# A change to a kernel

A Trainium2 kernel in raw Bass. Each change is traced through the code before it is run; then its result is given, and at the end why.

## The inputs

The reference program's inputs, by name, type and shape:

~~~text
x: float32 [1, 1024, 128]
ctx_1024: float32 [1, 6404, 128]
mask_1x1xSxS2_ik1: int32 [1, 1, 1024, 6404]
L0_attn_W_in: float32 [128, 4096]
L0_attn_b_in: float32 [4096]
L0_attn_W_out: float32 [1024, 128]
L0_attn_b_out: float32 [128]
L0_ffn_router_W: float32 [128, 8]
L0_ffn_router_b: float32 [8]
L0_ffn_W1: float32 [8, 128, 512]
L0_ffn_b1: float32 [8, 512]
L0_ffn_W2: float32 [8, 512, 128]
L0_ffn_b2: float32 [8, 128]
L1_attn_Wq: float32 [128, 1024]
L1_attn_Wk: float32 [128, 512]
L1_attn_Wv: float32 [128, 512]
L1_attn_Wo: float32 [1024, 128]
L1_xattn_Wv: float32 [8, 8]
L1_xattn_Wk: float32 [8, 8]
L1_xattn_Wq: float32 [8, 8]
L1_xattn_Wo: float32 [128, 128]
L1_xattn_bo: float32 [128]
L1_ffn_ln1_w: float32 [128]
L1_ffn_ln1_b: float32 [128]
L1_ffn_w_qkv: float32 [128, 384]
L1_ffn_w_proj: float32 [128, 128]
L1_ffn_ln2_w: float32 [128]
L1_ffn_ln2_b: float32 [128]
L1_ffn_gate_w: float32 [128, 8]
L1_ffn_gate_b: float32 [8]
L1_ffn_w1: float32 [8, 128, 512]
L1_ffn_w2: float32 [8, 512, 128]
~~~

## The kernel

This version passes the check below. Parts that the changes do not touch are left out, as marked.

~~~python
from contextlib import ExitStack, nullcontext
import numpy as np
import concourse.bass as bass
from concourse import mybir
from concourse.alu_op_type import AluOpType as ALU
F32 = mybir.dt.float32
BF16 = mybir.dt.bfloat16
I32 = mybir.dt.int32
ACT = mybir.ActivationFunctionType
AX = mybir.AxisListType
P = 128
T = 1024
HALF = 512
NT = T // P
KEYS = 6404
NC = -(-KEYS // P)
KPAD = NC * P
HEADS = 16
GROUPS = HEADS // 4
PAIRS = HEADS // 2
D0 = 64
D1 = 32
D8 = 8
# ... lines 24 to 30 left out
BOUND_LIMIT = 30.0
class Names:
    def __init__(self, nc, ctx, stage):
        self.nc, self.ctx, self.stage, self.sems = nc, ctx, stage, []
        ctx.callback(self.clear)
    def sem(self, name):
        self.sems.append(self.nc.alloc_semaphore(f"{self.stage}_{name}"))
        return self.sems[-1]
    def sb(self, name, shape, dt=F32):
        return self.ctx.enter_context(self.nc.sbuf_tensor(f"{self.stage}_{name}", shape, dt))
# ... lines 41 to 44 left out
                def _(pool):
                    self.nc.clear_and_free_semaphores(self.sems)
class Count:
    def __init__(self, eng, sem, base=0):
        self.eng, self.sem, self.base, self.n = eng, sem, base, 0
    def up(self, ins):
        ins.then_inc(self.sem, 1)
        self.n += 1
    def done(self):
        self.eng.wait_ge(self.sem, self.base + self.n)
def half(ap, h):
    return ap[:, h * HALF:(h + 1) * HALF]
# ... lines 57 to 66 left out
        Q = n.sb("Q", [P, 2, T])
        K = n.sb("K", [P, 2, T])
        sq = n.sb("sq", [P, 2, T])
        V = n.sb("V", [P, 2, NT, P])
# ... lines 71 to 75 left out
        rec = n.sb("rec", [P, T])
        wost = n.sb("wost", [P, 2, P])
        H = n.sb("H", [P, T])
        norms = n.sb("norms", [P, 34])
        rows = n.sb("rows", [P, 2])
        s_const, s_set = n.sem("const"), n.sem("set")
        s_w = [n.sem("w0"), n.sem("w1")]
# ... lines 83 to 85 left out
        s_dve = n.sem("dve")
# ... lines 87 to 90 left out
        s_pv = n.sem("pv")
# ... lines 92 to 314 left out
def layer_norm(nc, PS, name, onesd, resid, to, Y=None, bias=None, keep=None, also=None, scale=None, shift=None):
# ... lines 316 to 322 left out
        early = n.sb("early", [P, 1])
        s_set, s_z, s_mean, s_d, s_sq, s_var, s_ln, s_r, s_m, s_out = (
            n.sem(k) for k in ("set", "z", "mean", "d", "sq", "var", "ln", "r", "m", "out"))
# ... lines 326 to 355 left out
            def _(pe):
                for h in range(2):
                    if Y is not None:
                        pe.wait_ge(s_z, h + 1)
                    pe.matmul(PS[:, MEAN[h], :], onesd[:, :], half(src, h), start=True, stop=True).then_inc(s_mean, 1)
                for h in range(2):
                    pe.wait_ge(s_sq, h + 1)
                    pe.matmul(PS[:, VAR[h], :], onesd[:, :], half(sq, h), start=True, stop=True).then_inc(s_var, 1)
# ... lines 364 to 376 left out
def context_mlp(nc, PS, x, w, Y, cross):
    RING = 3
    STEPS = NC // RING
    W3 = RING * P
    assert NC % RING == 0 and STEPS == 2 * NT + 1 and Y == 6
    V, kmax, bad = cross["V"], cross["kmax"], cross["bad"]
# ... lines 383 to 386 left out
        W = n.sb("W", [P, 2 * P])
# ... lines 388 to 396 left out
        s_mask, s_looked, s_dve = n.sem("mask"), n.sem("looked"), n.sem("dve")
        s_w, s_c = n.sem("w"), [n.sem("c0"), n.sem("c1")]
# ... lines 399 to 403 left out
        s_rest = n.sem("rest")
        s_st = [n.sem("st0"), n.sem("st1")]
# ... lines 406 to 410 left out
        def flat(t):
            return t.rearrange("q a b -> q (a b)")
        with nc.Block() as block:
            @block.sync
            def _(sp):
                def load(i, b):
                    sp.wait_ge(s_out, 3 * i if not isinstance(i, int) or i else 1)
                    sp.dma_start(C[:, b, :, :], w["ctx"][bass.ds(RING * i, RING)].rearrange("c p f -> p c f")
                                 ).then_inc(s_c[b], 16)
                sp.dma_start(W[:, :], w["cross_w"][:, 0:2 * P]).then_inc(s_w, 16)
                steps(sp, load)
# ... lines 422 to 543 left out
def routed_mlp(nc, PS, name, x, ident, w, func, weighted):
    Y = (4, 6)
    with ExitStack() as ctx:
        n = Names(nc, ctx, name)
        W = n.sb("W", [P, 2, 2 * FF])
# ... lines 549 to 558 left out
        E = n.sb("E", [P, NT, EXPERTS])
        top = n.sb("top", [P, NT, 1])
        G = n.sb("G", [P, NT, EXPERTS])
        GT = n.sb("GT", [EXPERTS, T])
        s_small, s_w = n.sem("small"), [n.sem("w0"), n.sem("w1")]
        s_logits, s_dve, s_e, s_gates, s_gt, s_gtc = (n.sem(k) for k in ("logits", "dve", "e", "gates", "gt", "gtc"))
        s_h, s_a, s_y, s_comb = (n.sem(k) for k in ("h", "a", "y", "comb"))
        def flat(t):
            return t.rearrange("q a b -> q (a b)")
        with nc.Block() as block:
            @block.sync
            def _(sp):
                sp.dma_start(small[:, 0:320], w["small"]).then_inc(s_small, 16)
                for e in range(2):
                    sp.dma_start(W[:, e, :], w["experts"][e]).then_inc(s_w[e], 16)
                with sp.Fori(1, EXPERTS // 2) as i:
                    for k in range(2):
                        sp.wait_ge(s_y, (2 * i + k - 1) * FC + 2)
                        sp.dma_start(W[:, k, :], w["experts"][bass.ds(2 * i + k, 1)].rearrange("a p f -> (a p) f")
                                     ).then_inc(s_w[k], 16)
# ... lines 579 to 647 left out
            def _(dve):
# ... lines 649 to 667 left out
                gates = dve.tensor_tensor(G[:, :, :], L[:, :, :], top[:, :, :].to_broadcast(all8), ALU.is_equal)
                if weighted:
# ... lines 670 to 676 left out
                    gates = dve.tensor_tensor(G[:, :, :], G[:, :, :], top[:, :, :].to_broadcast(all8), ALU.mult)
# ... lines 678 to 693 left out
NARROW_BLOCKS = [[(i, j) for j in range(3) for i in range(3)]]
WIDE_BLOCKS = [[(0, 0), (0, 1), (1, 0)], [(1, 1), (0, 2), (2, 0)]]
def when(eng, flag, value):
    return nullcontext() if flag is None else eng.If(eng.value_load(flag[0:1, 0:1], min_val=0, max_val=1) == value)
def attention(nc, PS, name, w, wide, cus, scale, maxes, V, out, ident, identb, flag=None, early=None):
    d = D1 if wide else D8
    blocks = WIDE_BLOCKS if wide else NARROW_BLOCKS
    tiles = len(blocks)
    B = len(blocks[0]) * d
    EDGE = B // 32 * 32
# ... lines 704 to 709 left out
    NB = 3 if maxes else 2
    RING = 2 if maxes else 3
    UNROLL = 6
    with ExitStack() as ctx:
# ... lines 714 to 719 left out
        E = n.sb("E", [P, 2, 4, T])
        vst = n.sb("vst", [P, 2, per, 4, 32])
        ones = n.sb("ones", [P, 32])
        O = n.sb("O", [P, 1 if maxes else GROUPS, T])
# ... lines 724 to 728 left out
        s_set = [n.sem(f"set{b}") for b in range(NB)]
        s_vst = n.sem("vst")
# ... lines 731 to 733 left out
        s_s = n.sem("s")
        s_e = n.sem("e")
        s_pv = n.sem("pv")
        s_v = n.sem("v")
# ... lines 738 to 743 left out
        s_to = n.sem("to")
        s_ot = n.sem("ot")
        s_dve = n.sem("dve")
        def flat(t):
            return t.rearrange("q a b -> q (a b)")
# ... lines 749 to 770 left out
        with nc.Block() as block:
            @block.gpsimd
            def _(pool):
              with when(pool, flag, 1):
                if early is None:
                    for b in range(1, NB):
                        zero(pool, b)
# ... lines 778 to 935 left out
            def _(dve):
              with when(dve, flag, 1):
# ... lines 938 to 997 left out
                for sg in range(GROUPS * per):
# ... lines 999 to 1021 left out
                    else:
                        if g and maxes:
                            dve.wait_ge(s_to, 2 * g)
                        dve.wait_ge(s_pv, (sg + 1) * cus + 2)
                        dve.tensor_copy(O[:, 0 if maxes else g, :], flat(PS[:, 6:8, :])).then_inc(s_acc, 1)
                    if not wide and maxes:
                        divide(g)
                if wide:
                    for piece in range(8):
                        quotient(GROUPS * per - 1, piece)
# ... lines 1032 to 1043 stand in the diff
                    for t in range(NT):
                        last = pe.transpose(PS[:, 2 + t // 4, (t % 4) * P:(t % 4 + 1) * P], H[:, t, :], ident[:, :])
                    last.then_inc(s_t, 1)
                    pe.wait_ge(s_c, 1)
                for h in range(2):
                    for g in range(groups):
                        of = half(HT, h) if ident is not None else H[:, g, h * HALF:(h + 1) * HALF]
# ... lines 1051 to 1053 left out
            def _(dve):
                if ident is not None:
                    dve.wait_ge(s_t, 1)
                    dve.tensor_copy(HT[:, :], PS[:, 2:4, :].rearrange("q a b -> q (a b)")).then_inc(s_c, 1)
# ... lines 1058 to 1062 left out
        W = n.sb("W", [P, 2, 2 * P])
# ... lines 1064 to 1067 left out
        S = n.sb("S", [P, 2, T])
        R = n.sb("R", [P, 2, 2, T])
        parts = n.sb("parts", [P, 2, 3, T], BF16)
        s_w, s_v = [n.sem("w0"), n.sem("w1")], n.sem("v")
        s_eo, s_ta = n.sem("eo"), n.sem("ta")
        s_vals, s_prod, s_wo = n.sem("vals"), n.sem("prod"), n.sem("wo")
        s_left = [n.sem(f"left{r}") for r in range(3)]
        s_part = [n.sem(f"part{r}") for r in range(3)]
        s_st = [n.sem("st0"), n.sem("st1")]
        def flat(t):
            return t.rearrange("q a b -> q (a b)")
        with nc.Block() as block:
            @block.sync
            def _(sp):
                sp.dma_start(wv[:, :], w["wv"]).then_inc(s_v, 16)
                sp.dma_start(wo2[:, :, :], w["wo2"]).then_inc(s_v, 16)
                for o in range(OPS):
                    b = o % 2
                    if o >= 2:
                        sp.wait_ge(s_ta, 2 * (o - 1))
                    sp.dma_start(W[:, b, :], w["weq"][o]).then_inc(s_w[b], 16)
                    sp.dma_start(C[:, b, :, :], w["tables"][o]).then_inc(s_w[b], 16)
# ... lines 1090 to 1164 left out
def plain_operands(nc, PS, name, x, weights, q, k, V, wproj):
    with ExitStack() as ctx:
        n = Names(nc, ctx, name)
        R = n.sb("R", [P, 2, 3, T])
        parts = n.sb("parts", [P, 2, 3, T], BF16)
        W = n.sb("W", [P, 3 * P])
        s_w, s_qk, s_act, s_rest, s_v, s_vals, s_st = (n.sem(t) for t in ("w", "qk", "act", "rest", "v", "vals", "st"))
        with nc.Block() as block:
            @block.sync
            def _(sp):
                sp.dma_start(W[:, :], weights[:, 0:3 * P]).then_inc(s_w, 16)
                sp.dma_start(wproj[:, :], weights[:, 3 * P:4 * P]).then_inc(s_w, 16)
                for o, to in enumerate((q, k)):
                    sp.wait_ge(s_act, 3 * o + 3)
                    sp.dma_start(to.rearrange("r f t -> f r t"), parts[:, o, :, :]).then_inc(s_st, 16)
                sp.wait_ge(s_st, 32)
            @block.tensor
            def _(pe):
                pe.wait_ge(s_w, 32)
                for o in range(2):
                    for h in range(2):
                        last = pe.matmul(PS[:, 2 * o + h, :], W[:, o * P:(o + 1) * P], half(x, h), start=True, stop=True)
                    last.then_inc(s_qk, 1)
                for c in range(NT):
                    last = pe.matmul(PS[:, 4 + c // 4, (c % 4) * P:(c % 4 + 1) * P], x[:, c * P:(c + 1) * P],
                                     W[:, 2 * P:3 * P], start=True, stop=True, skip_group_check=True)
                last.then_inc(s_v, 1)
            @block.scalar
            def _(act):
                for o in range(2):
                    for r in range(3):
                        if r == 0:
                            act.wait_ge(s_rest, 3 * o + 1)
                        else:
                            act.wait_ge(s_rest, 3 * o + 1 + r)
                        act.activation(parts[:, o, r, :], R[:, o, r, :], ACT.Copy).then_inc(s_act, 1)
            @block.vector
            def _(dve):
                for o in range(2):
                    dve.wait_ge(s_qk, o + 1)
                    dve.tensor_copy(R[:, o, 0, :], PS[:, 2 * o:2 * o + 2, :].rearrange("q a b -> q (a b)")).then_inc(s_rest, 1)
                    for r in range(1, 3):
                        dve.wait_ge(s_act, 3 * o + r)
                        dve.wait_ge(s_rest, 3 * o + r)
                        dve.tensor_tensor(R[:, o, r, :], R[:, o, r - 1, :], parts[:, o, r - 1, :], ALU.subtract
                                          ).then_inc(s_rest, 1)
# ... lines 1211 to 1346 stand in the diff
        s_set, s_ld, s_mask = n.sem("set"), n.sem("ld"), n.sem("mask")
        s_bias = n.sem("bias")
        s_s, s_add = n.sem("s"), n.sem("add")
        s_top, s_sub = n.sem("top"), n.sem("sub")
        s_e, s_t, s_tc = n.sem("e"), n.sem("t"), n.sem("tc")
# ... lines 1352 to 1357 stand in the diff
                body(2 * i + 1, 1)
                body(2 * i + 2, 0)
        def tiles(eng, body, before=None):
# ... lines 1361 to 1365 left out
        loads = 16 * 2 * len(NARROW_BLOCKS[0])
        with nc.Block() as block:
            @block.sync
# ... lines 1369 to 1374 stand in the diff
                        for to, of, part in ((Q, w["q"], i), (K, w["k"], j)):
                            sp.dma_start(to[r * D8:(r + 1) * D8, :, :],
                                         of[part, bass.ds(g * 32, 32), :].rearrange("(j i) t -> i j t", i=D8)
                                         ).then_inc(s_ld, 16)
                def masks(g, t):
                    sp.wait_ge(s_bias, g * NT + t + 1)
                    sp.dma_start(mask[:, :], w["mask"][bass.ds(t * P, P), :]).then_inc(s_mask, 16)
                tiles(sp, masks, load)
            @block.tensor
            def _(pe):
              with when(pe, flag, 0):
                pe.sem_inc(s_pv, 2)
                pe.sem_inc(s_t, 2)
                def tile(g, t):
                    pe.wait_ge(s_ld, g * loads + loads)
                    for j in range(4):
                        u = (g * NT + t) * 4 + j
                        pe.wait_ge(s_add, u * STEPS + 2)
                        def scores(i, b):
                            pe.wait_ge(s_add, u * STEPS + i + 1)
                            pe.matmul(PS[:, b, 0:W3], Q[:, j, bass.ds(t * P, P)], K[:, j, bass.ds(i * W3, W3)],
                                      start=True, stop=True).then_inc(s_s, 1)
                        steps(pe, scores)
                        pe.wait_ge(s_o, u + 1)
                        def weigh(i, b):
# ... lines 1400 to 1406 left out
                            for c in range(3):
                                of = ET[:, b, c * P:(c + 1) * P]
                                pe.matmul(PS[:, 6, 0:D8], of, V[:, bass.ds(3 * i + c, 1), bass.ds(g * 32 + j * D8, D8)
                                                                ].rearrange("q a b -> q (a b)"),
                                          start=first and c == 0, stop=False, skip_group_check=True)
                                last = pe.matmul(PS[:, 7, 0:D8], of, ones[:, :], start=first and c == 0, stop=False,
                                                 skip_group_check=True)
# ... lines 1414 to 1419 stand in the diff
                act.sem_inc(s_e, 2)
                def tile(g, t):
                    for j in range(4):
                        u = (g * NT + t) * 4 + j
                        act.wait_ge(s_sub, u + 1)
                        act.wait_ge(s_t, u * STEPS + 2)
                        def exponentials(i, b):
                            act.wait_ge(s_t, u * STEPS + i + 1)
                            act.activation(E[:, b, :], S[:, bass.ds(i * W3, W3)], ACT.Exp, scale=CROSS_SCALE).then_inc(s_e, 1)
                        steps(act, exponentials)
                tiles(act, tile)
            @block.vector
            def _(dve):
              with when(dve, flag, 0):
                dve.sem_inc(s_add, 2)
                dve.sem_inc(s_tc, 2)
                dve.sem_inc(s_o, 1)
                dve.sem_inc(s_bias, 1)
                dve.memset(Q.rearrange("q a b -> q (a b)"), 0.0).then_inc(s_set, 1)
                dve.memset(K.rearrange("q a b -> q (a b)"), 0.0).then_inc(s_set, 1)
# ... lines 1440 to 1445 stand in the diff
                    dve.wait_ge(s_bias, g * NT + t + 2)
                    for j in range(4):
                        u = (g * NT + t) * 4 + j
                        dve.wait_ge(s_e, u * STEPS + 2)
                        def add(i, b):
                            at = bass.ds(i * W3, W3)
                            dve.wait_ge(s_s, u * STEPS + i + 1)
                            dve.tensor_tensor(S[:, at], PS[:, b, 0:W3], bias[:, at], ALU.add).then_inc(s_add, 1)
# ... lines 1454 to 1459 left out
                        def copy(i, b):
                            dve.wait_ge(s_t, u * STEPS + i + 3)
                            dve.wait_ge(s_pv, u * STEPS + i + 1)
                            dve.tensor_copy(ET[:, b, :], PS[:, 2 + b, 0:W3]).then_inc(s_tc, 1)
                        steps(dve, copy)
                        dve.wait_ge(s_pv, u * STEPS + STEPS + 2)
                        dve.reciprocal(rec[:, :], PS[:, 7, 0:1]).then_inc(s_rec, 1)
                        dve.wait_ge(s_rec, u + 1)
                        dve.tensor_scalar(out[:, bass.ds(t, 1), bass.ds(g * 32 + j * D8, D8)].rearrange("q a b -> q (a b)"),
# ... lines 1469 to 1492 stand in the diff
        normed = n.sb("normed", [P, T])
        xa = n.sb("xa", [P, T])
        xxa = n.sb("xxa", [P, T])
        layer_norm(nc, PS, "lastn1", onesd, x, normed, scale=cols[:, 2:3], shift=cols[:, 3:4])
        with ExitStack() as inner:
            m = Names(nc, inner, "lastat")
            V = m.sb("V", [P, NT, P])
            H = m.sb("H", [P, NT, P])
            wproj = m.sb("wproj", [P, P])
            w = {"q": nc.dram_tensor("last_q", (3, P, T), BF16).ap(), "k": nc.dram_tensor("last_k", (3, P, T), BF16).ap(),
                 "mrow": nc.dram_tensor("last_m", (GROUPS, 3 * 4 * NT, P), BF16).ap(),
# ... lines 1504 to 1510 left out
def decoder(nc, a, out):
    with ExitStack() as ctx:
        n = Names(nc, ctx, "all")
        PS = ctx.enter_context(nc.psum_tensor("banks", [P, 8, HALF], F32))
        x = n.sb("x", [P, T])
        onesd = n.sb("onesd", [P, P])
        ident = n.sb("ident", [P, P])
        identb = n.sb("identb", [P, P], BF16)
        cols = n.sb("cols", [P, 8])
# ... lines 1520 to 1522 left out
            def _(sp):
                sp.dma_start(x[:, :], a["xT"]).then_inc(s_in, 16)
                sp.dma_start(ident[:, :], a["ident"]).then_inc(s_in, 16)
                sp.dma_start(identb[:, :], a["identb"]).then_inc(s_in, 16)
                sp.dma_start(cols[:, :], a["cols"]).then_inc(s_in, 16)
                sp.wait_ge(s_in, 64)
            @block.vector
            def _(dve):
                dve.memset(onesd[:, :], 1.0 / P).then_inc(s_mem, 1)
                dve.wait_ge(s_mem, 1)
        distance_attention(nc, PS, x, a, 6)
        layer_norm(nc, PS, "ln1", onesd, x, x, Y=6, bias=cols[:, 0:1])
        cross = {"V": n.sb("crossV", [P, NC, P]), "kmax": n.sb("crosskmax", [P, NC // 3 + 1]), "bad": n.sb("bad", [P, 4]),
                 "k": nc.dram_tensor("cross_k", (3, P, KPAD), BF16).ap(),
                 "kaux": nc.dram_tensor("cross_kaux", (4, KPAD), BF16).ap()}
        context_mlp(nc, PS, x, a, 6, cross)
# ... lines 1539 to 1548 stand in the diff
            def _(sp):
                sp.dma_start(out, x[:, :]).then_inc(s_out, 16)
                sp.wait_ge(s_out, 16)
# ... lines 1552 to 1558 left out
    return np.concatenate([c.transpose(0, 2, 1), c], axis=2)
def _experts(w1, w2):
    w2 = w2.reshape(EXPERTS, FC, P, P).transpose(0, 2, 1, 3).reshape(EXPERTS, P, FF)
    return np.concatenate([w1, w2], axis=2)
# ... lines 1563 to 1575 left out
def _rotary(wq, wk, wv, wo):
# ... lines 1577 to 1584 left out
    tables = np.stack(tables).astype(np.float32).reshape(2, 2, GROUPS, P, T).transpose(0, 2, 3, 1, 4)
    wo = wo.reshape(GROUPS, P, 2, P).transpose(1, 2, 0, 3).reshape(P, 2, HALF)
    return {"rot_w": weights, "rot_tables": tables.reshape(2 * GROUPS, P, 2, T), "rot_wv": wv, "rot_wo": wo}
# ... lines 1588 to 1599 stand in the diff
            "kaux": np.repeat(np.array([[0], [1], [1], [1]]), KPAD, axis=1).astype(bf16),
            "identb": np.eye(P).astype(bf16)}
def _layout(inputs):
    f = {k: np.asarray(v) for k, v in inputs.items()}
    W = f["L0_attn_W_in"].reshape(P, PAIRS, 2, 4, D0)
# ... lines 1605 to 1610 left out
    rows = np.zeros((P, 2), np.float32)
    rows[64, 0] = rows[97, 1] = 1.0
# ... lines 1613 to 1646 left out
~~~

## The check

Each version is built for the chip and then run in the instruction-level simulator with its race detector on. The run must end, and the outputs must be finite and agree with the reference within bounds. A version can fail by a data race, a semaphore race, a deadlock, NaN or inf, wrong values, a read of memory that it has not written, or a refusal by the build. The simulator fills memory that was never written with NaN and refuses most reads of bytes that still belong to an earlier tile. The race detector takes semaphore waits and drains, with what follows from them, as order. Queue order serves between TensorE's matmuls and transposes, except in the row-tile case below; on another engine it does not order a compute instruction's write after an earlier compute instruction's read, whatever the distance. It also counts as data races, when nothing orders them, two engines on one PSUM bank and 32-partition quadrant, reads included; two matmuls from different row tiles of one tiling mode into one bank and quadrant; and two Pool instructions in which different Q7 cores both read or both write the same 16 partitions, the cores being counted from each operand's start partition. A wait on an engine's compute instruction covers its earlier compute instructions. Most reads of SBUF or PSUM bytes last written under another tensor's name are refused, padding included.

## Change 1, to the kernel above

~~~diff
--- before.py
+++ after.py
@@ -1032,12 +1032,16 @@
                 if not wide and not maxes:
                     for g in range(GROUPS):
                         divide(g)
-def project(nc, PS, name, weight, H, groups, ident=None):
+def project(nc, PS, name, weight, H, groups, ident=None, early=None):
     with ExitStack() as ctx:
         n = Names(nc, ctx, name)
         HT = n.sb("HT", [P, T])
         s_t, s_c, s_p = n.sem("t"), n.sem("c"), n.sem("p")
         with nc.Block() as block:
+            if early is not None:
+                @block.sync
+                def _(sp):
+                    early(sp)
             @block.tensor
             def _(pe):
                 if ident is not None:
@@ -1211,136 +1215,318 @@
                 dve.wait_ge(s_v, 1)
                 dve.tensor_copy(V[:, :, :], PS[:, 4:6, :].rearrange("q a (b c) -> q (a b) c", c=P)).then_inc(s_vals, 1)
                 dve.wait_ge(s_vals, 1)
-def rotary_attention(nc, PS, x, a, ident, identb):
+def rotary_attention(nc, PS, x, a, wo, H, ident, identb):
     with ExitStack() as ctx:
         n = Names(nc, ctx, "rot")
         V = n.sb("V", [P, NT, HALF])
-        wo = n.sb("wo", [P, HALF])
-        H = n.sb("H", [P, GROUPS, T])
         w = {"q": nc.dram_tensor("rot_q", (3, HALF, T), BF16).ap(), "k": nc.dram_tensor("rot_k", (3, HALF, T), BF16).ap(),
              "mrow": nc.dram_tensor("rot_m", (GROUPS, 3 * 4 * NT, P), BF16).ap(),
              "weq": a["rot_w"], "tables": a["rot_tables"], "wv": a["rot_wv"], "wo2": a["rot_wo"],
              "qaux": a["qaux"], "kaux": a["kaux"][:, 0:T]}
         rotary_operands(nc, PS, "rotop", x, w, V, wo)
         attention(nc, PS, "rotat", w, True, NT // 2, 0.5, True, V, H, ident, identb)
-        project(nc, PS, "rotpr", wo, H, GROUPS)
 CROSS_SCALE = 1.0 / float(np.sqrt(np.float32(P)))
-def cross_operands(nc, PS, name, x, w, cross, wo, Q, K, flag):
+CROSS_BLOCKS = [(0, 0), (0, 1), (1, 0), (1, 1), (0, 2), (2, 0)]
+CROSS_ROWS = len(CROSS_BLOCKS) * D8
+ROWS = CROSS_ROWS + 4
+class CrossTiles:
+    def __init__(self, nc, ctx, a, cross):
+        n = Names(nc, ctx, "crpre")
+        self.a, self.cross = a, cross
+        self.K = n.sb("K", [P, 4, KPAD], BF16)
+        self.wq = n.sb("wq", [P, P])
+        self.wq8 = n.sb("wq8", [P, PAIRS * P])
+        self.kh8 = n.sb("kh8", [P, PAIRS * P])
+        self.heads = n.sb("heads", [P, HEADS])
+        self.rows = n.sb("rows", [P, 3])
+        self.sel = n.sb("sel", [P, P])
+        self.wo = n.sb("wo", [P, GROUPS * P])
+        self.s_w = n.sem("w")
+        self.s_k = [n.sem("k0"), n.sem("k1")]
+    def keys(self, sp, g):
+        b = g % 2
+        for s in range(2):
+            for r, (_, j) in enumerate(CROSS_BLOCKS):
+                at = 64 * s + r * D8
+                of = self.cross["k"][j, g * 32:(g + 1) * 32, :].rearrange("(u s i) t -> s i u t", s=2, i=D8)
+                sp.dma_start(self.K[at:at + D8, 2 * b:2 * b + 2, :], of[s]).then_inc(self.s_k[b], 16)
+    def early(self, sp):
+        a = self.a
+        for to, of in ((self.wq, a["cross_w"][:, 2 * P:3 * P]), (self.wq8, a["cross_wq8"]), (self.kh8, a["cross_heads8"]),
+                       (self.heads, a["heads"]), (self.rows, a["cross_rows"]), (self.sel, a["cross_sel"]),
+                       (self.wo, a["cross_wo4"])):
+            sp.dma_start(to[:, :], of).then_inc(self.s_w, 16)
+        for g in range(2):
+            for s in range(2):
+                at = 64 * s + CROSS_ROWS
+                sp.dma_start(self.K[at:at + 4, 2 * g:2 * g + 2, :], self.cross["kaux"].unsqueeze(1).to_broadcast([4, 2, KPAD])
+                             ).then_inc(self.s_k[g], 16)
+            self.keys(sp, g)
+    LOADED = 16 * 7
+    AUX = 16 * 2
+    KEYS = 16 * 2 * len(CROSS_BLOCKS)
+def cross_main(nc, PS, name, x, cross, tiles, On, qf, flag):
+    PASSES = 2 * GROUPS
+    BLOCKS = 4 * NC
+    UNITS = BLOCKS // 3
+    STEPS = NC // 3
+    NE = 6
+    assert BLOCKS % 3 == 0 and NC % 3 == 0 and UNITS == 4 * STEPS
     bad = cross["bad"]
-    EDGE = 9 * D8 // 32 * 32
+    V = cross["V"]
+    K = tiles.K
+    X = {}
+    for ps in range(PASSES):
+        for e in (("sums",) if ps else ()) + (("a", "b") if ps + 1 < PASSES else ()) + (("top0", "top1", "bad") if ps == 0 else ()):
+            X[ps, e] = len(X)
+    def consumed(ps):
+        return sum(1 for q, _ in X if q <= ps)
+    def done(ps, c):
+        return ps * NC + c + 1
+    def last_unit(ps, c):
+        return (ps * BLOCKS + 4 * c + 3) // 3
+    def spare(ps):
+        return 6 + (ps + 1) % 2
     with ExitStack() as ctx:
         n = Names(nc, ctx, name)
-        W = n.sb("W", [P, P])
-        heads = n.sb("heads", [P, HEADS])
+        Q = n.sb("Q", [P, PAIRS, T], BF16)
+        E = n.sb("E", [P, NE, 3, HALF])
+        vst = n.sb("vst", [P, 3, 3, 4, 32])
+        qa = n.sb("qa", [P, T])
         kh = n.sb("kh", [P, HEADS])
-        qf = n.sb("qf", [P, 3, T])
-        qa = n.sb("qa", [P, T])
-        qp = n.sb("qp", [P, 3, T], BF16)
-        bf = n.sb("bf", [HEADS, 2, T])
-        bp = n.sb("bp", [HEADS, 3, T], BF16)
         one = n.sb("one", [P, 1])
         total = n.sb("total", [1, 2])
-        s_w, s_zero, s_k, s_ka = n.sem("w"), n.sem("zero"), n.sem("k"), n.sem("ka")
-        s_q, s_qp, s_qr, s_qa, s_st = (n.sem(t) for t in ("q", "qp", "qr", "qa", "st"))
-        s_kh, s_bound, s_b, s_bad, s_sum, s_dve = (n.sem(t) for t in ("kh", "bound", "b", "bad", "sum", "dve"))
+        tops = n.sb("tops", [HEADS, 2])
+        p0 = n.sb("p0", [P, 2, HALF], BF16)
+        rest = n.sb("rest", [P, 2, HALF])
+        p1 = n.sb("p1", [P, 2, HALF], BF16)
+        O = n.sb("O", [P, 2, HALF])
+        rec = n.sb("rec", [P, HALF])
+        s_set, s_kh = n.sem("set"), n.sem("kh")
+        s_qn, s_qa, s_qf, s_piece, s_q = (n.sem(k) for k in ("qn", "qa", "qf", "piece", "q"))
+        s_s, s_e, s_v, s_pv = (n.sem(k) for k in ("s", "e", "v", "pv"))
+        s_xp, s_xc, s_o, s_on, s_y, s_dve = (n.sem(k) for k in ("xp", "xc", "o", "on", "y", "dve"))
         def flat(t):
             return t.rearrange("q a b -> q (a b)")
-        def first_keys(eng, r):
-            part = NARROW_BLOCKS[0][r][1]
-            eng.dma_start(K[0][r * D8:(r + 1) * D8, 0, :, :],
-                          cross["k"][part, 0:4 * D8, :].rearrange("(j i) t -> i j t", i=D8)
-                          ).then_inc(s_k if r == len(NARROW_BLOCKS[0]) - 1 else s_ka, 16)
         with nc.Block() as block:
+            @block.gpsimd
+            def _(pool):
+                pool.memset(vst.rearrange("q a b c e -> q (a b c e)"), 1.0).then_inc(s_set, 1)
+                pool.memset(one[:, :], 1.0).then_inc(s_set, 1)
             @block.sync
             def _(sp):
-                sp.dma_start(W[:, :], w["cross_w"][:, 2 * P:3 * P]).then_inc(s_w, 16)
-                sp.dma_start(heads[:, :], w["heads"]).then_inc(s_w, 16)
-                sp.dma_start(wo[:, :], w["cross_wo"]).then_inc(s_w, 16)
-                sp.wait_ge(s_qp, 3)
-                sp.dma_start(cross["q"].rearrange("r f t -> f r t"), qp[:, :, :]).then_inc(s_st, 16)
-                sp.wait_ge(s_b, 5)
-                sp.dma_start(cross["mrow"].rearrange("r h t -> h r t"), bp[:, :, :]).then_inc(s_st, 16)
-                sp.wait_ge(s_st, 32)
+                for g in range(2, GROUPS):
+                    sp.wait_ge(s_s, 2 * UNITS * (g - 1))
+                    tiles.keys(sp, g)
             @block.tensor
             def _(pe):
-                pe.wait_ge(s_w, 48)
-                for h in range(2):
-                    last = pe.matmul(PS[:, 4 + h, :], W[:, :], half(x, h), start=True, stop=True)
-                last.then_inc(s_q, 1)
-                pe.wait_ge(s_kh, 1)
+                def piece(bank, pair, qh, part):
+                    if part == 0:
+                        return pe.matmul(PS[:, bank, :], tiles.wq8[:, pair * P:(pair + 1) * P], half(x, qh),
+                                         start=True, stop=False)
+                    return pe.matmul(PS[:, bank, :], tiles.kh8[:, pair * P:(pair + 1) * P], half(qa, qh),
+                                     start=False, stop=True)
+                def scores(ps, u):
+                    g, qh = ps // 2, ps % 2
+                    if u == 0:
+                        if qh == 0:
+                            pe.wait_ge(tiles.s_k[g % 2], tiles.AUX + tiles.KEYS * (g // 2 + 1))
+                        pe.wait_ge(s_q, 2 * (ps + 1))
+                    at = ps * UNITS + u
+                    if at >= 2:
+                        pe.wait_ge(s_e, at - 1)
+                    for k in range(3):
+                        c, j = (3 * u + k) // 4, (3 * u + k) % 4
+                        pair, s = j // 2, 64 * (j % 2)
+                        last = pe.matmul(PS[:, 3 * (at % 2) + k, :], K[s:s + ROWS, 2 * (g % 2) + pair, c * P:(c + 1) * P],
+                                         Q[s:s + ROWS, 2 * g + pair, qh * HALF:(qh + 1) * HALF], start=True, stop=True)
+                    last.then_inc(s_s, 1)
+                def values(ps, c):
+                    pe.wait_ge(s_e, last_unit(ps, c) + 1)
+                    if c % 3 == 0:
+                        pe.wait_ge(s_v, ps * STEPS + c // 3 + 1)
+                    if c == 0:
+                        if ps == 0:
+                            pe.wait_ge(s_qa, 2)
+                            pe.wait_ge(s_qf, 2)
+                        else:
+                            pe.wait_ge(s_xc, consumed(ps - 1))
+                    for j in range(4):
+                        at = ps * BLOCKS + 4 * c + j
+                        last = pe.matmul(PS[32 * j:32 * j + 32, 6 + ps % 2, :], vst[:, (ps * STEPS + c // 3) % 3, c % 3, j, :],
+                                         E[:, at // 3 % NE, at % 3, :], start=(c == 0), stop=(c == NC - 1),
+                                         skip_group_check=True)
+                    last.then_inc(s_pv, 1)
+                def extra(ps, u):
+                    if ps and u == 6:
+                        pe.wait_ge(s_o, ps)
+                        pe.wait_ge(s_xc, X[ps, "sums"])
+                        pe.matmul(PS[:, spare(ps), :], tiles.sel[:, :], O[:, (ps - 1) % 2, :], start=True, stop=True
+                                  ).then_inc(s_xp, 1)
+                        return True
+                    for e, p, at in (("a", 0, 12), ("b", 1, 24)):
+                        if (ps, e) in X and u in (at, at + 4):
+                            if u == at:
+                                pe.wait_ge(s_xc, X[ps, e])
+                            of = piece(spare(ps), 2 * ((ps + 1) // 2) + p, (ps + 1) % 2, (u - at) // 4)
+                            if u > at:
+                                of.then_inc(s_xp, 1)
+                            return True
+                    for h, at in ((0, 36), (1, 48)):
+                        if ps == 0 and u == at:
+                            pe.wait_ge(s_xc, X[0, f"top{h}"])
+                            pe.matmul(PS[0:HEADS, spare(0), :], kh[:, :], half(qa, h), start=True, stop=True).then_inc(s_xp, 1)
+                            return True
+                    if ps == 0 and u == 60:
+                        pe.wait_ge(s_xc, X[0, "bad"])
+                        pe.matmul(PS[0:1, spare(0), 0:3], one[:, :], bad[:, 0:3], start=True, stop=True).then_inc(s_xp, 1)
+                        return True
+                    if ps == PASSES - 1 and u in (20, 24, 28, 32):
+                        g = (u - 20) // 4
+                        if g == 0:
+                            pe.wait_ge(s_xc, len(X))
+                            pe.wait_ge(s_on, PASSES - 1)
+                        pe.matmul(PS[:, spare(ps), :], tiles.wo[:, g * P:(g + 1) * P], On[:, g, 0:HALF], start=(g == 0),
+                                  stop=(g == GROUPS - 1), skip_group_check=True)
+                        return True
+                    return False
+                pe.wait_ge(tiles.s_w, tiles.LOADED)
+                pe.matmul(PS[:, 6, :], tiles.wq[:, :], half(x, 0), start=True, stop=True).then_inc(s_qn, 1)
+                for p in range(2):
+                    piece(4 + p, p, 0, 0)
+                pe.wait_ge(s_kh, 2)
                 pe.wait_ge(s_qa, 1)
-                for h in range(2):
-                    last = pe.matmul(PS[0:HEADS, 6 + h, :], kh[:, :], half(qa, h), start=True, stop=True)
-                last.then_inc(s_bound, 1)
-                pe.wait_ge(s_bad, 1)
-                pe.matmul(PS[0:1, 0, 0:3], one[:, :], bad[:, 0:3], start=True, stop=True).then_inc(s_sum, 1)
-            @block.gpsimd
-            def _(pool):
-                for b in range(2):
-                    pool.memset(K[b][EDGE:P].rearrange("q a b c -> q (a b c)").bitcast(F32), 0.0).then_inc(s_zero, 1)
-                    if b == 0:
-                        pool.wait_ge(s_zero, 1)
-                        first_keys(pool, len(NARROW_BLOCKS[0]) - 1)
-                pool.wait_ge(s_zero, 2)
-                pool.wait_ge(s_k, 16)
+                for p in range(2):
+                    piece(4 + p, p, 0, 1).then_inc(s_piece, 1)
+                pe.matmul(PS[:, 7, :], tiles.wq[:, :], half(x, 1), start=True, stop=True).then_inc(s_qn, 1)
+                pe.wait_ge(s_set, 2)
+                gone = 0
+                for ps in range(PASSES):
+                    for u in range(UNITS):
+                        scores(ps, u)
+                        ready = gone < PASSES * NC and last_unit(gone // NC, gone % NC) <= ps * UNITS + u - 2
+                        if not extra(ps, u) and ready:
+                            values(gone // NC, gone % NC)
+                            gone += 1
+                while gone < PASSES * NC:
+                    values(gone // NC, gone % NC)
+                    gone += 1
+                pe.wait_ge(s_o, PASSES)
+                pe.matmul(PS[:, 0, :], tiles.sel[:, :], O[:, (PASSES - 1) % 2, :], start=True, stop=True).then_inc(s_xp, 1)
+                for g in range(GROUPS):
+                    if g == GROUPS - 1:
+                        pe.wait_ge(s_on, PASSES)
+                    last = pe.matmul(PS[:, 7, :], tiles.wo[:, g * P:(g + 1) * P], On[:, g, HALF:T], start=(g == 0),
+                                     stop=(g == GROUPS - 1), skip_group_check=True)
+                last.then_inc(s_y, 1)
             @block.scalar
             def _(act):
-                for r in range(len(NARROW_BLOCKS[0]) - 1):
-                    first_keys(act, r)
-                act.wait_ge(s_qr, 1)
-                act.activation(qa[:, :], qf[:, 0, :], ACT.Abs).then_inc(s_qa, 1)
-                for r in range(3):
-                    act.wait_ge(s_qr, r + 1)
-                    act.activation(qp[:, r, :], qf[:, r, :], ACT.Copy).then_inc(s_qp, 1)
-                act.wait_ge(s_ka, 16 * (len(NARROW_BLOCKS[0]) - 1))
+                for h in range(2):
+                    act.wait_ge(s_qn, h + 1)
+                    act.activation(half(qa, h), PS[:, 6 + h, :], ACT.Abs).then_inc(s_qa, 1)
+                for at in range(PASSES * UNITS):
+                    act.wait_ge(s_s, at + 1)
+                    if at >= NE:
+                        block_of = 3 * (at - NE) + 2
+                        act.wait_ge(s_pv, done(block_of // BLOCKS, block_of % BLOCKS // 4))
+                    act.activation(flat(E[:, at % NE, :, :]), flat(PS[:, 3 * (at % 2):3 * (at % 2) + 3, :]), ACT.Exp,
+                                   scale=CROSS_SCALE).then_inc(s_e, 1)
             @block.vector
             def _(dve):
                 own = Count(dve, s_dve)
-                own.up(dve.memset(one[:, :], 1.0))
-                for b in range(2):
-                    own.up(dve.memset(Q[b][EDGE:P].rearrange("q a b c -> q (a b c)").bitcast(F32), 0.0))
-                dve.wait_ge(s_w, 48)
-                dve.tensor_scalar(kh[:, :], heads[:, :], cross["kmax"][:, NC // 3:NC // 3 + 1], None, ALU.mult
-                                  ).then_inc(s_kh, 1)
-                dve.wait_ge(s_q, 1)
-                dve.tensor_copy(qf[:, 0, :], flat(PS[:, 4:6, :])).then_inc(s_qr, 1)
-                for r in range(2):
-                    dve.wait_ge(s_qp, r + 1)
-                    dve.wait_ge(s_qr, r + 1)
-                    dve.tensor_tensor(qf[:, r + 1, :], qf[:, r, :], qp[:, r, :], ALU.subtract).then_inc(s_qr, 1)
-                dve.wait_ge(s_bound, 1)
-                bounds = flat(PS[0:HEADS, 6:8, :])
-                dve.tensor_scalar(bp[:, 0, :], bounds, -1.0, None, ALU.mult).then_inc(s_b, 1)
-                own.up(dve.tensor_reduce(bad[0:HEADS, 2:3], bounds, AX.X, ALU.max))
-                dve.wait_ge(s_b, 1)
-                dve.scalar_tensor_tensor(bf[:, 0, :], bounds, -1.0, bp[:, 0, :], ALU.mult, ALU.subtract).then_inc(s_b, 1)
-                dve.wait_ge(s_b, 2)
-                dve.tensor_copy(bp[:, 1, :], bf[:, 0, :]).then_inc(s_b, 1)
-                dve.wait_ge(s_b, 3)
-                dve.tensor_tensor(bf[:, 1, :], bf[:, 0, :], bp[:, 1, :], ALU.subtract).then_inc(s_b, 1)
-                dve.wait_ge(s_b, 4)
-                dve.tensor_copy(bp[:, 2, :], bf[:, 1, :]).then_inc(s_b, 1)
-                own.done()
-                dve.tensor_scalar(bad[0:HEADS, 2:3], bad[0:HEADS, 2:3], BOUND_LIMIT / CROSS_SCALE, None, ALU.is_gt
-                                  ).then_inc(s_bad, 1)
-                dve.wait_ge(s_sum, 1)
-                own.up(dve.tensor_reduce(total[:, 0:1], PS[0:1, 0, 0:3], AX.X, ALU.add))
-                own.done()
-                own.up(dve.tensor_scalar(flag[:, :], total[:, 0:1], 0.0, None, ALU.is_equal))
-                own.done()
-def cross_general(nc, PS, name, w, V, out, ident, flag):
+                def split(bank, b, pair, qh):
+                    own.up(dve.tensor_scalar(p0[:, b, :], PS[:, bank, :], tiles.rows[:, 0:1], None, ALU.add))
+                    own.done()
+                    left = dve.scalar_tensor_tensor(rest[:, b, :], p0[:, b, :], tiles.rows[:, 1:2], PS[:, bank, :],
+                                                    ALU.mult, ALU.add)
+                    own.up(left)
+                    own.done()
+                    own.up(dve.tensor_copy(p1[:, b, :], rest[:, b, :]))
+                    own.done()
+                    dve.scalar_tensor_tensor(Q[:, pair, qh * HALF:(qh + 1) * HALF], p1[:, b, :], tiles.rows[:, 2:3],
+                                             rest[:, b, :], ALU.mult, ALU.add).then_inc(s_q, 1)
+                def stage(at):
+                    ps, k = at // STEPS, at % STEPS
+                    g = ps // 2
+                    if at >= 3:
+                        dve.wait_ge(s_pv, 3 * (at - 2))
+                    of = V[:, 3 * k:3 * k + 3, g * 32:(g + 1) * 32].rearrange("q a (b c) -> q a b c", c=D8)
+                    dve.tensor_copy(vst[:, at % 3, :, :, 0:D8], of).then_inc(s_v, 1)
+                def out_of(ps):
+                    dve.wait_ge(s_pv, done(ps, NC - 1))
+                    dve.tensor_copy(O[:, ps % 2, :], PS[:, 6 + ps % 2, :]).then_inc(s_o, 1)
+                def quotient(ps, bank):
+                    own.up(dve.reciprocal(rec[:, :], PS[:, bank, :]))
+                    own.done()
+                    dve.tensor_tensor(On[:, ps // 2, (ps % 2) * HALF:(ps % 2 + 1) * HALF], O[:, ps % 2, :], rec[:, :],
+                                      ALU.mult).then_inc(s_on, 1)
+                dve.wait_ge(tiles.s_w, tiles.LOADED)
+                top = cross["kmax"][:, NC // 3:NC // 3 + 1]
+                dve.tensor_scalar(tiles.kh8[:, :], tiles.kh8[:, :], top, None, ALU.mult).then_inc(s_kh, 1)
+                dve.tensor_scalar(kh[:, :], tiles.heads[:, :], top, None, ALU.mult).then_inc(s_kh, 1)
+                for p in range(2):
+                    dve.wait_ge(s_piece, p + 1)
+                    split(4 + p, p, p, 0)
+                dve.wait_ge(s_set, 2)
+                stage(0)
+                stage(1)
+                for h in range(2):
+                    dve.wait_ge(s_qn, h + 1)
+                    dve.tensor_copy(half(qf, h), PS[:, 6 + h, :]).then_inc(s_qf, 1)
+                for at in range(PASSES * STEPS):
+                    ps, k = at // STEPS, at % STEPS
+                    if at >= 2:
+                        stage(at)
+                    if ps and k == 2:
+                        out_of(ps - 1)
+                    if ps and k == 4:
+                        dve.wait_ge(s_xp, X[ps, "sums"] + 1)
+                        quotient(ps - 1, spare(ps))
+                        dve.wait_ge(s_on, ps)
+                        dve.sem_inc(s_xc, 1)
+                    for e, p, when_ in (("a", 0, 6), ("b", 1, 9)):
+                        if (ps, e) in X and k == when_:
+                            dve.wait_ge(s_xp, X[ps, e] + 1)
+                            split(spare(ps), p, 2 * ((ps + 1) // 2) + p, (ps + 1) % 2)
+                            dve.sem_inc(s_xc, 1)
+                    for h, when_ in ((0, 11), (1, 14)):
+                        if ps == 0 and k == when_:
+                            dve.wait_ge(s_xp, X[0, f"top{h}"] + 1)
+                            own.up(dve.tensor_reduce(tops[:, h:h + 1], PS[0:HEADS, spare(0), :], AX.X, ALU.max))
+                            own.done()
+                            if h:
+                                own.up(dve.tensor_reduce(bad[0:HEADS, 2:3], tops[:, :], AX.X, ALU.max))
+                                own.done()
+                                own.up(dve.tensor_scalar(bad[0:HEADS, 2:3], bad[0:HEADS, 2:3], BOUND_LIMIT / CROSS_SCALE,
+                                                         None, ALU.is_gt))
+                                own.done()
+                            dve.sem_inc(s_xc, 1)
+                    if ps == 0 and k == 16:
+                        dve.wait_ge(s_xp, X[0, "bad"] + 1)
+                        own.up(dve.tensor_reduce(total[:, 0:1], PS[0:1, spare(0), 0:3], AX.X, ALU.add))
+                        own.done()
+                        own.up(dve.tensor_scalar(flag[:, :], total[:, 0:1], 0.0, None, ALU.is_equal))
+                        own.done()
+                        dve.sem_inc(s_xc, 1)
+                out_of(PASSES - 1)
+                dve.wait_ge(s_xp, len(X) + 1)
+                quotient(PASSES - 1, 0)
+                dve.wait_ge(s_y, 1)
+def cross_general(nc, PS, name, w, V, tiles, qf, wo, wide, ident, flag):
     STEPS = NC // 3
     W3 = 3 * P
     B = 9 * D8
     with ExitStack() as ctx:
         n = Names(nc, ctx, name)
         Q = n.sb("Q", [P, 4, T], BF16)
-        K = n.sb("K", [P, 4, KPAD], BF16)
+        K = tiles.K
+        E, ET = (t[:, 0:2 * W3].rearrange("q (b f) -> q b f", b=2) for t in (tiles.wq8, tiles.kh8))
+        left, HT = wide[:, 0:2, :], wide[:, 2, :]
+        out = wide[:, 3, :].rearrange("q (t f) -> q t f", f=P)
+        parts = n.sb("parts", [P, 3, T], BF16)
         mask = n.sb("mask", [P, KEYS], I32)
         bias = n.sb("bias", [P, KPAD])
         S = n.sb("S", [P, KPAD])
-        E = n.sb("E", [P, 2, W3])
-        ET = n.sb("ET", [P, 2, W3])
         ones = n.sb("ones", [P, D8])
         top = n.sb("top", [P, 1])
         rec = n.sb("rec", [P, 1])
@@ -1352,6 +1538,8 @@
         s_pv = n.sem("pv")
         s_rec = n.sem("rec")
         s_o = n.sem("o")
+        s_part, s_st = n.sem("part"), n.sem("st")
+        s_turn, s_ht = n.sem("turn"), n.sem("ht")
         def steps(eng, body):
             body(0, 0)
             with eng.Fori(0, STEPS // 2) as i:
@@ -1369,6 +1557,9 @@
             def _(sp):
               with when(sp, flag, 0):
                 sp.wait_ge(s_set, 4)
+                sp.wait_ge(s_part, 5)
+                sp.dma_start(w["q"].rearrange("r f t -> f r t"), parts[:, :, :]).then_inc(s_st, 16)
+                sp.wait_ge(s_st, 16)
                 def load(g):
                     sp.wait_ge(s_o, g * (NT * 4) + 1)
                     for r, (i, j) in enumerate(NARROW_BLOCKS[0]):
@@ -1414,6 +1605,13 @@
                             last.then_inc(s_pv, 1)
                         steps(pe, weigh)
                 tiles(pe, tile)
+                pe.wait_ge(s_o, GROUPS * NT * 4 + 1)
+                for t in range(NT):
+                    last = pe.transpose(PS[:, 2 + t // 4, (t % 4) * P:(t % 4 + 1) * P], out[:, t, :], ident[:, :])
+                last.then_inc(s_turn, 1)
+                pe.wait_ge(s_ht, 1)
+                for h in range(2):
+                    pe.matmul(PS[:, 6 + h, :], wo[:, :], half(HT, h), start=True, stop=True)
             @block.scalar
             def _(act):
               with when(act, flag, 0):
@@ -1440,6 +1638,13 @@
                 dve.memset(ones[:, :], 1.0).then_inc(s_set, 1)
                 dve.memset(bias[:, KEYS:KPAD], PADDED).then_inc(s_set, 1)
                 dve.wait_ge(s_set, 4)
+                dve.tensor_copy(parts[:, 0, :], qf[:, :]).then_inc(s_part, 1)
+                for r in range(2):
+                    dve.wait_ge(s_part, 2 * r + 1)
+                    of = qf[:, :] if r == 0 else left[:, 0, :]
+                    dve.tensor_tensor(left[:, r, :], of, parts[:, r, :], ALU.subtract).then_inc(s_part, 1)
+                    dve.wait_ge(s_part, 2 * r + 2)
+                    dve.tensor_copy(parts[:, r + 1, :], left[:, r, :]).then_inc(s_part, 1)
                 def tile(g, t):
                     dve.wait_ge(s_mask, (g * NT + t) * 16 + 16)
                     dve.tensor_scalar(bias[:, 0:KEYS], mask[:, :], 0, MASKED, ALU.is_equal, ALU.mult).then_inc(s_bias, 1)
@@ -1469,24 +1674,23 @@
                                           PS[:, 6, 0:D8], rec[:, 0:1], None, ALU.mult).then_inc(s_o, 1)
                 tiles(dve, tile)
                 dve.wait_ge(s_o, GROUPS * NT * 4 + 1)
-def cross_attention(nc, PS, x, a, cross, ident, identb):
+                dve.wait_ge(s_turn, 1)
+                dve.tensor_copy(HT, PS[:, 2:4, :].rearrange("q a b -> q (a b)")).then_inc(s_ht, 1)
+def cross_attention(nc, PS, x, a, cross, tiles, On, ident):
     with ExitStack() as ctx:
         n = Names(nc, ctx, "cross")
-        H = n.sb("H", [P, NT, P])
         wo = n.sb("wo", [P, P])
         flag = n.sb("flag", [1, 1], I32)
-        cross["q"] = nc.dram_tensor("cross_q", (3, P, T), BF16).ap()
-        cross["mrow"] = nc.dram_tensor("cross_m", (3, HEADS, T), BF16).ap()
-        w = {"qaux": a["qaux"], "mask": a["mask"], **cross}
-        with ExitStack() as inner:
-            m = Names(nc, inner, "crin")
-            Q = [m.sb(f"Q{b}", [P, 1, 4, T], BF16) for b in range(2)]
-            K = [m.sb(f"K{b}", [P, 1, 4, KPAD], BF16) for b in range(2)]
-            cross_operands(nc, PS, "crop", x, a, cross, wo, Q, K, flag)
-            attention(nc, PS, "crat", w, False, NC, CROSS_SCALE, False, cross["V"], H, ident, identb, flag=flag,
-                      early=(Q, K))
-        cross_general(nc, PS, "crgen", w, cross["V"], H, ident, flag)
-        project(nc, PS, "crpr", wo, H, 1, ident)
+        qf = n.sb("qf", [P, T])
+        s_wo = n.sem("wo")
+        w = {"mask": a["mask"], "k": cross["k"], "q": nc.dram_tensor("cross_q", (3, P, T), BF16).ap()}
+        with nc.Block() as block:
+            @block.sync
+            def _(sp):
+                sp.dma_start(wo[:, :], a["cross_wo"]).then_inc(s_wo, 16)
+                sp.wait_ge(s_wo, 16)
+        cross_main(nc, PS, "crat", x, cross, tiles, On, qf, flag)
+        cross_general(nc, PS, "crgen", w, cross["V"], tiles, qf, wo, On, ident, flag)
 def last_block(nc, PS, x, a, onesd, ident, identb, cols):
     with ExitStack() as ctx:
         n = Names(nc, ctx, "last")
@@ -1539,10 +1743,16 @@
         layer_norm(nc, PS, "ln2", onesd, x, x, Y=6)
         routed_mlp(nc, PS, "moe0", x, ident, {"small": a["small0"], "experts": a["experts0"]}, ACT.Relu, True)
         layer_norm(nc, PS, "ln3", onesd, x, x, Y=0)
-        rotary_attention(nc, PS, x, a, ident, identb)
-        layer_norm(nc, PS, "ln4", onesd, x, x, Y=0)
-        cross_attention(nc, PS, x, a, cross, ident, identb)
-        layer_norm(nc, PS, "ln5", onesd, x, x, Y=0, bias=cols[:, 1:2])
+        with ExitStack() as mid:
+            m = Names(nc, mid, "mid")
+            wide = m.sb("wide", [P, GROUPS, T])
+            wo = m.sb("wo", [P, HALF])
+            rotary_attention(nc, PS, x, a, wo, wide, ident, identb)
+            tiles = CrossTiles(nc, mid, a, cross)
+            project(nc, PS, "rotpr", wo, wide, GROUPS, early=tiles.early)
+            layer_norm(nc, PS, "ln4", onesd, x, x, Y=0)
+            cross_attention(nc, PS, x, a, cross, tiles, wide, ident)
+        layer_norm(nc, PS, "ln5", onesd, x, x, Y=6, bias=cols[:, 1:2])
         last_block(nc, PS, x, a, onesd, ident, identb, cols)
         with nc.Block() as block:
             @block.sync
@@ -1588,12 +1798,27 @@
 def _cross(wk, wv, wq, wo):
     blocks = np.zeros((P, 3, P), wk.dtype)
     heads = np.zeros((P, HEADS), np.float32)
+    wq8 = np.zeros((P, HEADS, D0), np.float32)
+    heads8 = np.zeros((P, HEADS, D0), np.float32)
+    rows = np.zeros((2, D0, 3), np.float32)
+    sel = np.zeros((4, 32, 4, 32), np.float32)
+    wo4 = np.zeros((4, 32, GROUPS, P), np.float32)
     for h in range(HEADS):
         at = slice(h * D8, (h + 1) * D8)
         for i, m in enumerate((wk, wv, wq)):
             blocks[at, i, at] = m.T
         heads[at, h] = 1.0
-    return {"cross_w": blocks.reshape(P, 3 * P), "cross_wo": wo.T, "heads": heads}
+        wq8[at, h, 0:CROSS_ROWS] = np.tile(wq.T, (1, len(CROSS_BLOCKS)))
+        heads8[at, h, CROSS_ROWS + 1:ROWS] = -1.0
+        wo4[h % 4, 0:D8, h // 4] = wo.T[at]
+    for r in range(ROWS):
+        part = CROSS_BLOCKS[r // D8][0] if r < CROSS_ROWS else r - CROSS_ROWS - 1
+        rows[:, r] = (1, 1, 0) if r == CROSS_ROWS else (0, -(part > 0), -(part > 1))
+    for j in range(4):
+        sel[j, D8, j] = 1.0
+    return {"cross_w": blocks.reshape(P, 3 * P), "cross_wo": wo.T, "heads": heads, "cross_wq8": wq8.reshape(P, PAIRS * P),
+            "cross_heads8": heads8.reshape(P, PAIRS * P), "cross_rows": rows.reshape(P, 3), "cross_sel": sel.reshape(P, P),
+            "cross_wo4": wo4.reshape(P, GROUPS * P)}
 def _aux():
     bf16 = mybir.dt.np(BF16)
     return {"qaux": np.repeat(np.array([[1], [0], [0], [0]]), T, axis=1).astype(bf16),
~~~

### Trace

1. Hunks in order.
- `project` gains `early`, a sync body; HT and semaphores are unchanged.
- `rotary_attention` takes `wo`, `H` from outside and loses its `project` call.
- `CrossTiles` is new: `K`, `wq`, `wq8`, `kh8`, `heads`, `rows`, `sel`, `wo`, `s_w`, `s_k`.
- `cross_main` replaces `cross_operands` and the narrow `attention`: PSUM 0..5 scores, 6 and 7 values and extras, semaphores `s_qn` to `s_y`.
- `cross_general` aliases K, E, ET, out, HT, left; adds parts, `s_part`, `s_st`, `s_turn`, `s_ht`, and a projection to banks 6, 7.
- `cross_attention`, `decoder`: allocation order, `wide` reused as On, `Y=6` for ln5.
- `_cross`: new host tables.

2. `project`/`early`. The sync body issues 7 loads on `s_w` (`LOADED` = 112) and, per g in 0..1, 2 aux loads and 12 key loads on `s_k[g]`: 32 + 192 = 224. PE waits `AUX + KEYS * (g // 2 + 1)`: 224 for g = 0, 1 and 416 for g = 2, 3. Reload g waits `s_s` ≥ 2·68·(g−1), that is, both passes of group g−2. The refill cannot begin before PE has passed 224, so no increment is shared between the two waits.

3. Space. Peak of `cross_general` in bytes: decoder 4096+512+512+256+32 = 5408; cross V, kmax, bad 26112+72+16 = 26200; wide and wo 16384+2048 = 18432; CrossTiles 52224+512+4096+4096+64+12+512+2048 = 63564; cross wo, flag, qf 4612; general Q 8192, parts 6144, mask 25616, bias and S 52224, small ones 40 = 92216. The total is 210432, against about 208 KiB in the Trainium skill's SBUF page. About 2.5 KiB remains, which covers rounding of a few small tensors. `cross_main` sums lower, about 194 thousand.

4. Host tables and the split. For a part-1 row, `rows` = (0, −1, 0): p0 = bf16(PS), rest = PS − p0, Q = bf16(rest). A part-2 row subtracts p1 too. Row 48 is (1, 1, 0) with PS = 0: p0 = 1, rest = 1, Q = 1, which multiplies the mask row of kaux. Rows 49..51 carry minus the bound in three parts against the all-one kaux rows. K rows `at = 64 * s + r * D8`, pair u: head 2u+s matches `pair, s = j // 2, 64 * (j % 2)`. `sel` takes partition 32j+8, where `vst` holds 1.0, so it broadcasts the sum. Values agree.

5. Score banks. NC = 51, BLOCKS = 204, UNITS = 68, STEPS = 17. Unit 0 uses banks 0..2, unit 1 banks 3..5, unit 2 waits `s_e` ≥ 1, the Exp of unit 0. Row tiles 0 and 64 alternate, but within a unit the three matmuls hit three banks; across reuse `s_e` orders them. The pieces in banks 4 and 5 are read by `split` before `s_q` = 2, on which unit 0 waits. These close.

6. E and vst reuse. Exp 6 waits `done(0, 0)` = 1; chunk 0 is issued at u = 3. Last: at = 543 waits block 3·537+2 = 1613, pass 7, chunk 46, issued before the tail needs unit 543. `stage(3)` waits `s_pv` ≥ 3, and chunk 9 waits `s_v` ≥ 4. Neither count overshoots.

7. Could the extras deadlock? X: a=0, b=1, top0=2, top1=3, bad=4, then sums 5, a 6, b 7, up to 24 entries. First: PE finishes "a" at u = 16; DVE waits for it at k = 6, after stage(6), which needs 12 chunks; chunk 11 is eligible at u = 17, and PE next blocks at u = 24 on `s_xc` ≥ 1. Middle: pass 1, `s_o` ≥ 1 at u = 6 needs `out_of(0)` at k = 2, after stage(19) with `s_pv` ≥ 51; chunk 50 is eligible at u = 1. Last: pass 7 waits `s_xc` ≥ 24 and `s_on` ≥ 7 at u = 20, both from k = 4, where stage needs chunk 5, eligible at u = 9. The tail's `len(X) + 1` = 25 is met by the final sel matmul. No cycle appears.

8. Extras' banks. Does DVE read the spare bank while PE writes it? Both PSUM reads in `split` are followed by `own.done()` before `dve.sem_inc(s_xc, 1)`, and the next writer waits for that count. `rest[b]` is rewritten only after the done of the later p0 instruction, which covers the earlier stt read. `out_of` precedes the reuse by `s_o`.

9. Banks 6 and 7 at the start. PE writes `PS[:, 6, :]` and increments `s_qn` to 1; later it writes `PS[:, 7, :]` and increments to 2. Two engines read each:
`act.wait_ge(s_qn, h + 1)` then `act.activation(half(qa, h), PS[:, 6 + h, :], ACT.Abs).then_inc(s_qa, 1)`;
`dve.wait_ge(s_qn, h + 1)` then `dve.tensor_copy(half(qf, h), PS[:, 6 + h, :]).then_inc(s_qf, 1)`.
Is ACT's read ordered with DVE's? For h = 0: DVE first waits `s_piece` ≥ 1, which PE raises after `pe.wait_ge(s_qa, 1)`; the Abs of bank 6 is finished. Ordered.

10. For h = 1: PE issues the bank 7 matmul after the pieces, so `s_piece` = 2 says nothing of the second Abs. DVE's waits before the copy are `tiles.s_w`, `s_piece`, its own count, `s_set` and `s_qn` ≥ 2. None descends from `s_qa` = 2. ACT waits only for `s_qn` ≥ 2 before its read, not for `s_qf`. The only wait for both is PE's `pe.wait_ge(s_qa, 2)` and `pe.wait_ge(s_qf, 2)` in `values(0, 0)`, which comes after both reads. So the Abs and the copy both read bank 7, all four quadrants, on ACT and DVE, unordered. The Trainium skill's PSUM page says ScalarE-read with VectorE-read on one bank and quadrant collides. The check counts that as a data race. DVE's splits and stages only make the overlap unlikely in time; no semaphore forbids it.

11. `cross_general`. `s_part` runs 1 to 5 as waited; the E and ET aliases are written before being read; K is memset before the loads. Its closing matmuls to banks 6, 7 have no increment, and what the end of a Block does is not printed. It runs only for flag 0, after step 10's site.

12. Forecast: no build refusal, deadlock or wrong value is found in the printed lines, and the space sum fits. The bank 7 pair of step 10 runs on every execution, early in `cross_main`, and is unordered on every schedule, so a data race should be reported first. The flag-0 tail ranks below it.

Verdict before the run: it fails with a data race (chance of passing: 7 in 100).

### Result

The version failed with a data race.

~~~text
PsumBankConflict: PSUM bank conflict (core 0): DVE READ(banks) and the earlier Activation READ(banks) both use PSUM bank 7, partitions 0-31, and nothing orders them: the earlier instruction is Activation instruction #390 and engine DVE is only synchronized with Activation instructions through #389.
Prior Instruction I-10939 : ACT Activation wait:S[crat_qn]>=2 out=[dt.float32@crat_qa_set+512:[[1024, 128], [1, 512]]] in=[dt.float32@banks_set+3584:[[4096, 128], [1, 512]], 0, 1, 0] func=ActivationFunctionType.Abs  update:S[crat_qa]++1
Current Instruction I-12593 : DVE TensorCopy wait:S[crat_qn]>=2 out=[dt.float32@cross_qf_set+512:[[1024, 128], [1, 512]]] in=[dt.float32@banks_set+3584:[[4096, 128], [1, 512]]]  update:S[crat_qf]++1
~~~

## Trying a fix

Step 10 found this: `ACT Activation` #390 is the second Abs into `crat_qa`, and the `DVE TensorCopy` into `cross_qf` reads the same bank 7 once `crat_qn` reaches 2. DVE is synchronized only through #389. It needs a wait on `s_qa`, raised by the Abs itself; bank 6 is already ordered.

~~~diff
--- before.py
+++ after.py
@@ -1473,4 +1473,5 @@
                 for h in range(2):
                     dve.wait_ge(s_qn, h + 1)
+                    dve.wait_ge(s_qa, h + 1)
                     dve.tensor_copy(half(qf, h), PS[:, 6 + h, :]).then_inc(s_qf, 1)
                 for at in range(PASSES * STEPS):
~~~

For h = 1 the copy now waits for `s_qa` = 2, so ACT has finished reading bank 7. Each Abs waits only for `s_qn`, never for `s_qf`, so no cycle arises. ACT raises `s_qa` twice in its own order, and no space or later count changes. Recounting the extras, the E and vst reuse and the tail showed no second conflict. The remaining risk is a fault in left-out lines or the flag-0 path. Chance of passing: 86 in 100.

The patched version passed the check.

The run confirms that the wait on `s_qa` removes the bank 7 conflict and that no other fault stops the check; the patched version was not run on a chip. The patch cures the fault. It gives up only the forbidden overlap of the two bank 7 reads, since for bank 6 the order already held. The kept `s_qn` wait is redundant, because each Abs follows it.

## Why change 1 failed

The deciding rule is that two engines may not use one PSUM bank and 32-partition quadrant unordered, reads included. The check states it, and so does the Trainium skill's PSUM page. In the kernel before the change Abs read SBUF, `qf[:, 0, :]`, and DVE alone read that PSUM result.

On a chip, overlapping reads raise `PSUM_COLLISION` and mostly return wrong data by that page. DVE reaches its copy after two splits and two stages, so actual overlap is unlikely; not run.

The trace in hindsight. Step 10 decided it, and step 9 rightly cleared bank 6. The patched version keeps every other line of the change, so its pass fits the closures of steps 2 to 8 as far as the check ran them. The doubt in step 11, the closing matmuls of `cross_general` without an increment, rested on the unprinted end of a Block. Those lines stand unchanged in the patched version, and whether its run took the flag 0 branch is not shown.

To carry over. When a change lets two engines use one PSUM bank and 32-partition quadrant, even only to read, check for each such pair that one access is ordered after the other, by a wait of its own, through a chain of other semaphores, or by drains with what follows from them. A shared wait on the producer gives no such order, and a chain that orders the first half need not reach the second.
